# Retimed late Wo-head conversion, a later start for DMA row transposes, and reordered sync-queue prefetch and GpSimd new-key copy

A Trainium2 kernel in raw Bass, reviewed for correctness before it was run.

## The reference

~~~python
import numpy as np
import jax
import jax.numpy as jnp
def _softmax(x, axis=-1):
    return jax.nn.softmax(x, axis=axis)
def _gelu(x):
    return jax.nn.gelu(x, approximate=True)
def _silu(x):
    return jax.nn.silu(x)
def _sigmoid(x):
    return jax.nn.sigmoid(x)
def _layernorm(x, axis=-1, eps=1e-05):
    m = jnp.mean(x, axis=axis, keepdims=True)
    v = jnp.var(x, axis=axis, keepdims=True)
    return (x - m) / jnp.sqrt(v + eps)
def _scatter_add(tgt, idx, src, axis=0):
    return tgt.at[idx].add(src)
def _segment_sum(src, seg, n):
    return jax.ops.segment_sum(src, seg, n)
kernel_name = 'mk_cond_resid_d2_seqx_r8_8d8e6d'
def setup_inputs(seed: int=0):
    np.random.seed(seed)
    _w = jnp.asarray
    def _rec_inputs():
        import jax
        import jax.numpy as jnp
        _rk = jax.random.key(seed)
        x = -7.109e-05 + 0.9999 * jax.random.normal(jax.random.fold_in(_rk, 1), (32, 32, 512), jnp.float32)
        _lenS = 32 - jax.random.randint(jax.random.fold_in(_rk, 7), (32,), 0, max(1, 32 // 4) + 1, jnp.int32)
        _lenS2 = 32 - jax.random.randint(jax.random.fold_in(_rk, 8), (32,), 0, max(1, 32 // 4) + 1, jnp.int32)
        itok_B_0_30 = jax.random.randint(jax.random.fold_in(_rk, 11), (32,), 0, 31, jnp.int32)
        itok_Bx16_0_63 = jax.random.randint(jax.random.fold_in(_rk, 12), (32, 16), 0, 64, jnp.int32)
        itok_B_207_1644 = jax.random.randint(jax.random.fold_in(_rk, 13), (32,), 207, 1645, jnp.int32)
        return (x, itok_B_0_30, itok_Bx16_0_63, itok_B_207_1644)
    x, itok_B_0_30, itok_Bx16_0_63, itok_B_207_1644 = _rec_inputs()
    def _L0_cond_setup():
        import jax, jax.numpy as jnp
        import numpy as np
        B, C, D, T, S = (64, 32, 32, 512, 32)
        key = jax.random.key(seed)
        k1, k2, k3 = jax.random.split(key, 3)
        x = jax.random.normal(k1, (B, C, T), dtype=jnp.float32)
        subjects = jax.random.randint(k2, (B,), 0, S, dtype=jnp.int64)
        weights = jax.random.normal(k3, (S, C, D), dtype=jnp.float32) * (1.0 / np.sqrt(C))
        return {'x': x, 'subjects': subjects, 'weights': weights}
    _L0_cond_all = _L0_cond_setup()
    _L0_cond_in = {k: v for k, v in _L0_cond_all.items() if k in ('weights',)}
    del _L0_cond_all
    def _L1_cond_setup():
        import jax, jax.numpy as jnp
        import numpy as np
        B, S, HID = (4, 128, 512)
        D, HQ, HK = (128, 32, 8)
        PAGES, PSIZE, NPP = (64, 32, 16)
        THETA = 10000.0
        EPS = 1e-06
        SCALE = 1.0 / float(np.sqrt(D))
        def _rmsnorm(t, w):
            var = jnp.mean(t * t, axis=-1, keepdims=True)
            return t * jax.lax.rsqrt(var + EPS) * w
        def _rope(t, pos):
            inv_freq = 1.0 / THETA ** (jnp.arange(0, D, 2, dtype=jnp.float32) / D)
            freqs = pos[..., None].astype(jnp.float32) * inv_freq
            cos = jnp.cos(freqs)[:, :, None, :]
            sin = jnp.sin(freqs)[:, :, None, :]
            t1, t2 = (t[..., :D // 2], t[..., D // 2:])
            return jnp.concatenate([t1 * cos - t2 * sin, t2 * cos + t1 * sin], axis=-1)
        key = jax.random.key(seed)
        ks = jax.random.split(key, 10)
        x = jax.random.normal(ks[0], (B, S, HID), jnp.float32)
        Wq = jax.random.normal(ks[1], (HQ * D, HID), jnp.float32) * 0.02
        Wk = jax.random.normal(ks[2], (HK * D, HID), jnp.float32) * 0.02
        Wv = jax.random.normal(ks[3], (HK * D, HID), jnp.float32) * 0.02
        Wo = jax.random.normal(ks[4], (HID, HQ * D), jnp.float32) * 0.02
        q_norm_w = jax.random.uniform(ks[5], (D,), jnp.float32)
        k_norm_w = jax.random.uniform(ks[6], (D,), jnp.float32)
        k_cache = jax.random.normal(ks[7], (PAGES, PSIZE, HK, D), jnp.float32)
        v_cache = jax.random.normal(ks[8], (PAGES, PSIZE, HK, D), jnp.float32)
        block_table = jnp.arange(B * NPP, dtype=jnp.int32).reshape(B, NPP)
        cache_seqlens = jax.random.randint(ks[9], (B,), 0, 475).astype(jnp.int32)
        return dict(x=x, Wq=Wq, Wk=Wk, Wv=Wv, Wo=Wo, q_norm_w=q_norm_w, k_norm_w=k_norm_w, k_cache=k_cache, v_cache=v_cache, block_table=block_table, cache_seqlens=cache_seqlens)
    _L1_cond_all = _L1_cond_setup()
    _L1_cond_in = {k: v for k, v in _L1_cond_all.items() if k in ('Wq', 'Wk', 'Wv', 'Wo', 'q_norm_w', 'k_norm_w', 'k_cache', 'v_cache')}
    del _L1_cond_all
    return {'x': x, 'itok_B_0_30': itok_B_0_30, 'itok_Bx16_0_63': itok_Bx16_0_63, 'itok_B_207_1644': itok_B_207_1644, 'L0_cond_weights': _L0_cond_in['weights'], 'L1_cond_Wq': _L1_cond_in['Wq'], 'L1_cond_Wk': _L1_cond_in['Wk'], 'L1_cond_Wv': _L1_cond_in['Wv'], 'L1_cond_Wo': _L1_cond_in['Wo'], 'L1_cond_q_norm_w': _L1_cond_in['q_norm_w'], 'L1_cond_k_norm_w': _L1_cond_in['k_norm_w'], 'L1_cond_k_cache': _L1_cond_in['k_cache'], 'L1_cond_v_cache': _L1_cond_in['v_cache']}
def reference(x, itok_B_0_30, itok_Bx16_0_63, itok_B_207_1644, L0_cond_weights, L1_cond_Wq, L1_cond_Wk, L1_cond_Wv, L1_cond_Wo, L1_cond_q_norm_w, L1_cond_k_norm_w, L1_cond_k_cache, L1_cond_v_cache):
    import jax
    import jax.numpy as jnp
    def _L0_cond_ref(x, subjects, weights):
        import jax, jax.numpy as jnp
        import numpy as np
        B, C, D, T, S = (64, 32, 32, 512, 32)
        w = weights[subjects]
        return jnp.einsum('bct,bcd->bdt', x, w)
    def _L1_cond_ref(x, Wq, Wk, Wv, Wo, q_norm_w, k_norm_w, k_cache, v_cache, block_table, cache_seqlens):
        import jax, jax.numpy as jnp
        import numpy as np
        B, S, HID = (4, 128, 512)
        D, HQ, HK = (128, 32, 8)
        PAGES, PSIZE, NPP = (64, 32, 16)
        THETA = 10000.0
        EPS = 1e-06
        SCALE = 1.0 / float(np.sqrt(D))
        def _rmsnorm(t, w):
            var = jnp.mean(t * t, axis=-1, keepdims=True)
            return t * jax.lax.rsqrt(var + EPS) * w
        def _rope(t, pos):
            inv_freq = 1.0 / THETA ** (jnp.arange(0, D, 2, dtype=jnp.float32) / D)
            freqs = pos[..., None].astype(jnp.float32) * inv_freq
            cos = jnp.cos(freqs)[:, :, None, :]
            sin = jnp.sin(freqs)[:, :, None, :]
            t1, t2 = (t[..., :D // 2], t[..., D // 2:])
            return jnp.concatenate([t1 * cos - t2 * sin, t2 * cos + t1 * sin], axis=-1)
        bsz, seqlen, _ = x.shape
        q = jnp.einsum('bsd,ed->bse', x, Wq).reshape(bsz, seqlen, HQ, D)
        k = jnp.einsum('bsd,ed->bse', x, Wk).reshape(bsz, seqlen, HK, D)
        v = jnp.einsum('bsd,ed->bse', x, Wv).reshape(bsz, seqlen, HK, D)
        q = _rmsnorm(q, q_norm_w)
        k = _rmsnorm(k, k_norm_w)
        pos = cache_seqlens[:, None] + jnp.arange(seqlen)[None, :]
        q = _rope(q, pos)
        k = _rope(k, pos)
        L = NPP * PSIZE
        kc = k_cache[block_table].reshape(bsz, L, HK, D)
        vc = v_cache[block_table].reshape(bsz, L, HK, D)
        k_all = jnp.concatenate([kc, k], axis=1)
        v_all = jnp.concatenate([vc, v], axis=1)
        valid_c = jnp.arange(L)[None, :] < cache_seqlens[:, None]
        valid = jnp.concatenate([valid_c, jnp.ones((bsz, seqlen), dtype=bool)], axis=1)
        rep = HQ // HK
        k_all = jnp.repeat(k_all, rep, axis=2)
        v_all = jnp.repeat(v_all, rep, axis=2)
        scores = jnp.einsum('bqhd,bkhd->bhqk', q, k_all) * SCALE
        scores = jnp.where(valid[:, None, None, :], scores, -1e+30)
        probs = jax.nn.softmax(scores, axis=-1)
        o = jnp.einsum('bhqk,bkhd->bqhd', probs, v_all)
        o = o.reshape(bsz, seqlen, HQ * D)
        return jnp.einsum('bse,de->bsd', o, Wo)
    x = x + _L0_cond_ref(x, itok_B_0_30, L0_cond_weights)
    x = x + _L1_cond_ref(x, L1_cond_Wq, L1_cond_Wk, L1_cond_Wv, L1_cond_Wo, L1_cond_q_norm_w, L1_cond_k_norm_w, L1_cond_k_cache, L1_cond_v_cache, itok_Bx16_0_63, itok_B_207_1644)
    return x
_drawn_inputs = setup_inputs
def setup_inputs(seed=0):
    import zlib
    import numpy as np
    out = dict(_drawn_inputs(seed))
    spreads = {}
    factors = {'L1_cond_Wk': 51.442,
     'L1_cond_Wv': 63.273,
     'L1_cond_q_norm_w': 3.514,
     'L1_cond_k_norm_w': 49.187,
     'L1_cond_k_cache': 8.0,
     'L1_cond_v_cache': 8.0}
    for name, (base, spread) in spreads.items():
        noise = np.random.default_rng([zlib.crc32(name.encode()), seed]).standard_normal(out[name].shape)
        drawn = base * np.exp(spread * noise) if base else spread * noise
        out[name] = jnp.asarray(drawn.astype(out[name].dtype))
    for name, factor in factors.items():
        out[name] = (out[name] * factor).astype(out[name].dtype)
    return out
~~~

## The kernel before

This version passed the check below.

Parts that the change does not touch are left out, as marked.

~~~python
from contextlib import ExitStack
import numpy as np
import concourse.bass as bass
from concourse import mybir
F32 = mybir.dt.float32
F32R = mybir.dt.float32r
F16 = mybir.dt.float16
BF16 = mybir.dt.bfloat16
I32 = mybir.dt.int32
ALU = mybir.AluOpType
ACT = mybir.ActivationFunctionType
SP_ENGINE = mybir.EngineType.SP
AX_X = mybir.AxisListType.X
P = 128
B, SEQ, HID = 32, 32, 512
D, HQ, HK = 128, 32, 8
PAGES, PSIZE, NPP = 64, 32, 16
L = NPP * PSIZE
KEYS = L + SEQ
EPS = 1e-6
SCALE = 1.0 / float(np.sqrt(D))
MASKED = 2.0**117
HALF_D = D // 2
MASK_W = SEQ + L + SEQ
GB = P // SEQ
NG = B // GB
KC = HID // P
CH = 512
HPC = CH // D
SCALE_BITS = 14
P_SCALE = 2.0**SCALE_BITS
FLOOR_QK, FLOOR_V = 1e-12, 1e-14
BIGGEST = 1e38
TINY_X, TINY_W = 1e-12, 1e-24
SPLIT = 2 * PSIZE
BLK = HPC * SPLIT
NHALF = HK // HPC
NCH = L // P
TWO_PI = 2.0 * np.pi
# ... lines 40 to 42 left out
ROUND_MAGIC = 1.5 * 2.0**23
PI_BELOW = 3.1415925
def words(tile):
    return tile[:].bitcast(F32)
def build(nc, x, rows_in, table, l0_w, wq_t, wk_t, wv_t, wo_t, norms_in, kc_t, v_cache, wv,
          fixed_d, key_pos_d, out):
    persist = ExitStack()
    NKCH = PAGES // GB
    ROWS2 = 2 * P
    NWV = HK * D // ROWS2
    NWO = HQ // 2
    NSCAN = 2 * NKCH + NWV + NWO
    NSUM = NSCAN + NG
    NTOP = 5
    QS, KS, VS, WS = 0, 1, 2, 3
    def allocate(stack):
        def sb(name, shape, dt=F32):
            return stack.enter_context(nc.sbuf_tensor(name, shape, dt))
        def psum(name, shape):
            return stack.enter_context(nc.psum_tensor(name, shape, F32))
        return sb, psum
    def sem(name):
        return persist.enter_context(nc.semaphore(name))
    k_pages_t = nc.dram_tensor("k_pages_t", (PAGES, D, NHALF * BLK), F16).ap()
    k_new_t = nc.dram_tensor("k_new_t", (B, D, NHALF * BLK), F16).ap()
    q_t = nc.dram_tensor("q_t", (B, D, HK * BLK), F16).ap()
    v_pages = nc.dram_tensor("v_pages", (PAGES * PSIZE, HK * 2 * D), F16).ap()
    v_new = nc.dram_tensor("v_new", (B, SEQ, HK, 2 * D), F16).ap()
    rows_d = nc.dram_tensor("rows_d", (P, GB, HK, NG), F32).ap()
    x0_d = nc.dram_tensor("x0_d", (NG, P, HID), F32).ap()
# ... lines 73 to 75 left out
    tok_pos, inv_freq = fixed[:, P + GB:P + GB + 1], fixed[:, P + GB + 1:]
    page_ids = sb("page_ids", [1, B * NPP], I32)
    v_row = sb("v_row", [P, B * NCH], I32)
    bound = sb("bound", [P, 4])
# ... lines 80 to 102 left out
    cos_t = sb("cos_t", [P, NG, HALF_D])
    page_f = sb("page_f", [P, B * NPP])
    table_all = sb("table_all", [P, B * NPP], I32)
    w_gath = sb("w_gath", [P, NG, SEQ])
    w_diag = sb("w_diag", [P, NG, GB, SEQ])
# ... lines 108 to 117 left out
    NCS = 4
    c_stage = [sb(f"c_stage{i}", [P, 2 * HK * D], F16) for i in range(NCS)]
    NCN = 4
    c_nat = [sb(f"c_nat{i}", [P, HK * D]) for i in range(NCN)]
    NRT = 3
    rot = [sb(f"rot{i}", [P, 2, HPC, D]) for i in range(NRT)]
    NRP = 3
# ... lines 125 to 127 left out
    NSQ = 4
# ... lines 129 to 150 left out
    x_norm = sb("x_norm", [P, NG])
    w_sq = sb("w_sq", [P, HQ])
    w_sum = sb("w_sum", [P, HQ])
    w_inv = sb("w_inv", [P, HQ])
    w_root = sb("w_root", [P, HQ])
    w_eps = sb("w_eps", [P, HQ])
    row_part = sb("row_part", [P, HPC, HK, NG])
    NST = 8
    stage = [sb(f"stage{i}", [P, 4 * BLK], F16) for i in range(NST)]
    NPJ = 3
# ... lines 161 to 168 left out
    WO_LEAD, WO_LOAD = 3, 4
    NPR = 6
    for i in range(2):
        kt.append(sb(f"kt{i}", [P, (NPP + 1) * NHALF * BLK], F16))
        qt.append(sb(f"qt{i}", [P, HK, BLK], F16))
        if i == 1:
# ... lines 175 to 179 left out
            split_by = sb("split_by", [P, NPR])
            wo = sb("wo", [P, HQ + WO_LEAD, 2, HID], F16)
        vs.append(sb(f"vs{i}", [P, NCH, HK, 2, D], F16))
    NPT = 4
    pt = [sb(f"pt{i}", [P, 2 * NCH, P], F16) for i in range(NPT)]
    ptn = [sb(f"ptn{i}", [3 * SEQ, 2, 2, P], F16) for i in range(2)]
    QUARTER = HQ // GB
    ot_hi = sb("ot_hi", [P, HQ * GB * SEQ], F16)
    ot_lo = sb("ot_lo", [P, HQ * GB * SEQ], F16)
    result = [sb(f"result{i}", [P, HID]) for i in range(2)]
    ps_s = psum("ps_s", [P, 3 * CH])
    NTB = 2
# ... lines 192 to 222 left out
    d_vs = [sem(f"d_vs{i}") for i in range(2)]
    d_vn = [sem(f"d_vn{i}") for i in range(2)]
    d_wo = [sem(f"d_wo{k}") for k in range(HQ // WO_LOAD)]
    d_res = [sem(f"d_res{i}") for i in range(2)]
    d_out = [sem(f"d_out{i}") for i in range(2)]
    d_x0 = sem("d_x0")
    t_qk, v_max, a_exp = sem("t_qk"), sem("v_max"), sem("a_exp")
    v_mask, p_zero = sem("v_mask"), sem("p_zero")
    t_t, a_thi, v_tlo = sem("t_t"), sem("a_thi"), sem("v_tlo")
    t_tn, a_tnhi, v_tnlo, p_tncopy = sem("t_tn"), sem("a_tnhi"), sem("v_tnlo"), sem("p_tncopy")
    t_pv, t_pvn = sem("t_pv"), sem("t_pvn")
    d_pt = [sem(f"d_pt{i}") for i in range(NPT)]
    v_split, a_phi, v_plo = sem("v_split"), sem("a_phi"), sem("v_plo")
    v_rec, p_norm, a_mask = sem("v_rec"), sem("p_norm"), sem("a_mask")
    a_wohi, v_wolo, p_wosc, p_wolo = sem("a_wohi"), sem("v_wolo"), sem("p_wosc"), sem("p_wolo")
    a_othi, v_otlo, t_y, v_res = sem("a_othi"), sem("v_otlo"), sem("t_y"), sem("v_res")
    chunks = [("q", wq_t, c) for c in range(HK)] + [("k", wk_t, 0), ("k", wk_t, 1), ("v", wv_t, 0), ("v", wv_t, 1)]
    units = [(c, g) for c in range(len(chunks)) for g in range(NG)]
    NCK = len(chunks)
    NU = len(units)
    NN = NG * (HK + NHALF)
    LAG = 3
    NCONV = 2 * NKCH
    PAGES_AT, XSUM_AT, K_TABLE_AT = 13, 2, 49
    KEYS_AT, NEXT_KEYS_AT, PREFETCH, NEW_V_AT = 54, 80, 87, 93
    WO_LOADS = {84: 0, 86: 1, 88: 2, 91: 3}
    WO_WITH_KEYS = {1: (5,), 2: (6,), 3: (7,)}
    WO_EARLY, WO_EARLY_AT, LATE_PAIRS = 12, 87, 32
    WO_POOL = (WO_EARLY, WO_EARLY + LATE_PAIRS // 2)
    SCORES_AT = NU - 3
    TOP_STEP = 3
    K_BOUND, V_BOUND, W_BOUND = 11, 47, 80
    def mixed(convs, scans):
        n = len(convs) + len(scans)
        out, taken = [], 0
        for i in range(n):
            if (i + 1) * len(scans) // n > taken:
                out.append(("scan", scans[taken]))
                taken += 1
            else:
                out.append(("conv", convs[i - taken]))
        return out
    V_SCANS, WO_SCANS = list(range(NKCH, 2 * NKCH + NWV)), list(range(2 * NKCH + NWV, NSCAN))
    K_CONVS, V_CONVS = list(range(NKCH)), list(range(NKCH, NCONV))
    TASKS = ([("scan", n) for n in range(NKCH)] + [("scan", n) for n in V_SCANS[:7]] + mixed(K_CONVS, V_SCANS[7:])
             + [("scan", n) for n in WO_SCANS[:7]] + mixed(V_CONVS, WO_SCANS[7:]))
    PAIRS = 6
    TASK_AT = 1
    TASK_OF = {what: t for t, what in enumerate(TASKS)}
    TASK_IN = {u: [] for u in range(NU)}
    for t in range(len(TASKS)):
        TASK_IN[TASK_AT + t // 2 if t < 2 * PAIRS else TASK_AT + t - PAIRS].append(t)
    def scan_on_dve(n):
        return n % 3 == 2
    def scanned(eng, n):
        if scan_on_dve(n):
# ... lines 279 to 281 left out
    NQ = NG * HK
    TOP_COLS = (slice(0, 1), slice(1, 4), slice(4, 5))
# ... lines 284 to 294 left out
    TOPS = {K_BOUND: (0, ((0, 0, NKCH),), k_scanned),
# ... lines 296 to 306 left out
    def squares_in(u):
        c, g = units[u]
        if c == 0 and g < 2:
            return [(1, 2 * g), (1, 2 * g + 1)]
        n = c + 2
        return [(n, j) for j in {4: (0,), 5: (1,), 6: (2,), 7: (3,)}.get(g, ())] if n < HK else []
    def sum_in(u):
        c, g = units[u]
        return c + 1 if c + 1 < HK and g == (2 if c == 0 else 0) else None
    def high_in(u):
        c, g = units[u]
# ... lines 318 to 327 left out
        nat = c_nat[TASK_OF["conv", n] % NCN][:]
        if conv_kind(n)[0] == "k":
            return nat.rearrange("p (a f) -> p a f", f=P)
        return nat.rearrange("p (j d) -> p j d", d=D)
    def conv_dst(n, part):
        return c_stage[n % NCS][:].rearrange("p (j s d) -> p j s d", s=2, d=D)[:, :, part, :]
    def conv_scale(n):
        at = KS if conv_kind(n)[0] == "k" else VS
        return scale[:, at:at + 1]
    def staged(u):
        return stage[u % NST][:].rearrange("p (b s f) -> p b s f", b=GB, s=2)
    def turned(u):
        return ps_rt[u % 2][:].rearrange("p (b f) -> p b f", b=GB)
    def turned_head(u, j):
        return ps_rt[u % 2][:].rearrange("p (b j t) -> p b j t", b=GB, j=HPC)[:, :, j, :]
    def v_staged(u, part):
        return stage[u % NST][:].rearrange("p (j s d) -> p j s d", j=HPC, s=2)[:, :, part, :]
    NHB = B * NHALF
    NP2 = B * HK
    AHEAD, BEHIND = 3, 2
    STEPS = NP2 + HPC
    GSTEPS = GB * HK
    NBG = GB * NHALF
    def at(i, place):
        n, rest = divmod(i - place, HPC)
        return n if rest == 0 and 0 <= n < NHB else None
    TN, TNE, TNC, OE = HPC - 1, HPC - 1, HPC, HPC + 2
    DMA_FIRST, STAGED, T_THIRD = 39, 3, 28
    def by_dma(i):
        return DMA_FIRST <= i < NP2 and i % HPC == HPC - 1
    def dma_no(i):
        return sum(by_dma(h) for h in range(i))
    def pe_no(i):
        return i - dma_no(i)
    def landed(eng, i):
        eng.wait_ge(d_pt[i % NPT], 16 * sum(by_dma(h) for h in range(i % NPT, i + 1, NPT)))
    def split_rows(i, part):
        return wo[:, HQ + dma_no(i) % STAGED, part, :]
    def old_keys(i):
        return probs_of(i)[:, SEQ * (i % 2):SEQ * (i % 2) + L]
    def new_keys(i):
        return probs_of(i)[:, (1 - i % 2) * L:(1 - i % 2) * L + SEQ]
    def pt_part(i, part):
        return pt[i % NPT][:, NCH * part:NCH * (part + 1)].rearrange("p c r -> p (c r)")
    tjobs = []
    for i in range(NP2):
        if not by_dma(i):
            tjobs.append(("t", i))
        if at(i, TN) is not None:
            tjobs.append(("tn", at(i, TN)))
    tjob_no = {t: n for n, t in enumerate(tjobs)}
    t_banks = [0]
    for kind, i in tjobs[1:]:
        t_banks.append((t_banks[-1] + 1) % (3 if (i if kind == "t" else HPC * i + TN) < T_THIRD else NTB))
    def t_bank(kind, i):
        return (*ps_t, ps_y)[t_banks[tjob_no[kind, i]]]
    def held_by(n):
        return max((m for m in range(n) if t_banks[m] == t_banks[n]), default=-1)
    Y_AT = {r: (r + 1,) for r in range(-1, 3)} | {3: (4, 5), 4: (6, 7)} | {r: (r + 3,) for r in range(5, HQ - 3)}
    Y_LAST = {-1: range(0, 4), 0: range(4, 10), 1: range(10, 16), 2: range(16, HQ)}
    Y_OUT, Y_OUT_LAST = HQ - 3, 3
# ... lines 389 to 395 left out
    def y_out(i):
        g = y_group(i)
        return g if g >= 0 and i - GSTEPS * (g + 1) == (Y_OUT if g + 1 < NG else Y_OUT_LAST) else None
    def head_at(g, n):
        if g % 2 == 1:
            return n
        k, j = divmod(n, QUARTER)
        return HQ // NHALF * (k // NHALF) + NHALF * j + k % NHALF
    def head_tokens(tile, g, n):
        if g % 2 == 1:
            return tile[:].rearrange("p (m h) -> p m h", h=HQ)[:, :, n]
        k, j = divmod(n, QUARTER)
        return tile[:].rearrange("p (k m j) -> p k m j", k=GB, j=QUARTER)[:, k, :, j]
    def row_order(rows, g):
        return rows if g % 2 == 1 else rows.rearrange("(a t) h -> t a h", a=GB)
    FIRST = (NPP // 2, NPP // 2 - 1)
    def score_cols(i):
        return (CH - SEQ * FIRST[0], CH + SEQ * (NPP + 1 - FIRST[0]))[i % 2]
    def rows_of(i):
        b, j = divmod(i, HK)
        g, a = divmod(b, GB)
        return row_scale[:, a, j, g:g + 1]
    def mask_at(i):
        return SEQ * (1 - i % 2)
    def probs_of(i):
        return probs[:, (i % NPR) // 2, (i % 2) * KEYS:(i % 2 + 1) * KEYS]
    def col(tile, i):
        return tile[:, i % NPR:i % NPR + 1]
    def wo_words(first, count):
        return wo[:, first + WO_LEAD:first + WO_LEAD + count].rearrange("p n s f -> p (n s f)").bitcast(F32)
    def early_heads(u):
        first = 2 * (u - WO_EARLY_AT)
        return (first, first + 1) if 0 <= first < WO_EARLY else ()
    def late_head(i):
        if i >= LATE_PAIRS:
            n = WO_EARLY + LATE_PAIRS // 2 + i - LATE_PAIRS
        else:
            n = WO_EARLY + i // 2 if i % 2 == 1 else HQ
        return n if 0 <= i and n < HQ else None
    def on_pool(n):
        return n in range(*WO_POOL) and n % 4 == 3
    def by_pool(n):
        return max(0, min(n, WO_POOL[1]) - WO_POOL[0]) // 4
    def wo_done(eng, n):
        if n - by_pool(n) > 0:
            eng.wait_ge(v_wolo, n - by_pool(n))
        if by_pool(n) > 0:
            eng.wait_ge(p_wolo, by_pool(n))
    def ot_of(tile, n):
        b, h = divmod(n, NHALF)
        g, a = divmod(b, GB)
        if g % 2 == 1:
            return tile[:].rearrange("p (a t s h) -> p a s t h", a=GB, t=SEQ, s=NHALF)[:, a, h]
        return tile[:].rearrange("p (s q a j) -> p s q a j", s=NHALF, a=GB, j=QUARTER)[:, h, :, a]
    def evacuated(eng, n):
        if n < 0:
            return
        kind, i = tjobs[n]
        if kind == "t":
            eng.wait_ge(v_tlo, pe_no(i + 1))
        else:
            eng.wait_ge(v_tnlo, i + 1)
    def context(n):
        return ps_o[n % 2][:].rearrange("p (h t) -> p t h", t=SEQ if n // NBG % 2 == 1 else NHALF * SEQ)
    def all_stored(eng):
        for i in range(NST):
            eng.wait_ge(d_st[i], 16 * (NU // NST))
        converted(eng, NCONV)
    def converted(eng, n):
        for i in range(NCS):
            eng.wait_ge(d_cst[i], 16 * len(range(i, n, NCS)))
    with persist, nc.Block() as block:
        @block.sync
        def _(sp):
# ... lines 470 to 505 left out
            sp.wait_ge(d_gath[NG - 1], 16)
            sp.dma_start(table_all[:], table.rearrange("(a b) n -> a (b n)", a=1).to_broadcast((P, B * NPP))
                         ).then_inc(d_table, 16)
            sp.dma_start(key_pos[:], key_pos_d.to_broadcast((P, MASK_W))).then_inc(d_const2, 16)
            for n in range(NCN):
                load_c(n)
            def load_queries(b):
# ... lines 513 to 515 left out
                sp.dma_start(qt[s][:].rearrange("p j f -> p (j f)"), q_t[b]).then_inc(d_qt[s], 16)
                edge = kt[s][:].rearrange("p (a f) -> p a f", f=BLK)[:, 0:2 * NPP + 2:2 * NPP + 1, :]
                sp.dma_start(edge, k_new_t[b].rearrange("d (h f) -> d h f", h=NHALF)).then_inc(d_kt[s], 16)
            def load_pages(b, first, count):
                s = b % 2
                at = b * NPP + first
                _, pages = nc.values_load_multi_w_load_instructions(
                    page_ids[0:1, at:at + count], engines=[SP_ENGINE], min_val=0, max_val=PAGES - 1,
                    skip_runtime_bounds_check_because="page_ids is clamped to the pages on the vector engine")
                for pg, page in enumerate(pages):
                    to = BLK + (first + pg) * NHALF * BLK
# ... lines 527 to 539 left out
            for u in range(NU):
                c, g = units[u]
                if u == NG:
                    sp.wait_ge(v_x0, NG)
                    sp.dma_start(x0_d.rearrange("g p h -> p g h"), x0[:]).then_inc(d_x0, 16)
                if g == 0 and c + 2 < NCK:
                    load_w(c + 2)
                if LAG < u <= NN + LAG:
# ... lines 548 to 577 left out
                if u == KEYS_AT:
                    converted(sp, NKCH)
                    sp.wait_ge(v_rope, 4)
                    sp.wait_ge(v_vrow, 1)
                if KEYS_AT <= u < KEYS_AT + NPP:
                    load_pages(0, u - KEYS_AT, 1)
                if u == PREFETCH:
                    for i in range(NST):
# ... lines 586 to 588 left out
                if u == NEXT_KEYS_AT:
                    converted(sp, NCONV)
                if NEXT_KEYS_AT <= u < NEXT_KEYS_AT + NPP:
                    load_pages(1, u - NEXT_KEYS_AT, 1)
                if u in WO_LOADS:
                    wo_scanned(sp)
# ... lines 595 to 608 left out
                                 stage[un % NST][:]).then_inc(d_st[un % NST], 16)
            un = NU - 1
            cn, gn = units[un]
            sp.wait_ge(v_proj, un + 1)
            k = HPC * chunks[cn][2]
            sp.dma_start(v_new[GB * gn:GB * (gn + 1), :, k:k + HPC].rearrange("b t j f -> (b t) (j f)"),
                         stage[un % NST][:]).then_inc(d_st[un % NST], 16)
            def load_residual(g):
                if g >= 2:
                    sp.wait_ge(d_out[g % 2], 16 * (g // 2))
                sp.dma_start(result[g % 2][:], row_order(x0_d[g], g)).then_inc(d_res[g % 2], 16)
            def store_out(g):
                sp.wait_ge(v_res, g + 1)
                sp.dma_start(row_order(out[GB * g:GB * (g + 1)].rearrange("b s t -> (b s) t"), g), result[g % 2][:]
                             ).then_inc(d_out[g % 2], 16)
            all_stored(sp)
            sp.wait_ge(d_x0, 16)
            load_wo(len(WO_LOADS))
            load_new_v(1)
            def turn_rows(i):
                sp.wait_ge(v_plo, dma_no(i + 1))
                sp.wait_ge(t_pv, i - NPT + 1)
                sp.dma_start_transpose(pt[i % NPT][:], wo[:, HQ + dma_no(i) % STAGED].rearrange("p s f -> p (s f)")
                                       ).then_inc(d_pt[i % NPT], 16)
            def turn_last(i):
                if by_dma(i):
                    turn_rows(i)
            AHEAD_OF_TURN = 6
            for b in range(B):
                turn_last(HK * b + HPC - 1)
                if b + 2 < B:
                    load_queries(b + 2)
                    load_pages(b + 2, 0, AHEAD_OF_TURN)
                turn_last(HK * b + HK - 1)
                if b + 2 < B:
                    load_pages(b + 2, AHEAD_OF_TURN, NPP - AHEAD_OF_TURN)
                    load_new_v(b + 2)
                for k in WO_WITH_KEYS.get(b + 1, ()):
                    load_wo(k)
                g, a = divmod(b - GB, GB)
                if a == 1 and g >= 0:
                    if g >= 1:
                        store_out(g - 1)
                    load_residual(g)
            load_residual(NG - 1)
            store_out(NG - 2)
            store_out(NG - 1)
            for i in range(2):
                sp.wait_ge(d_out[i], 16 * NG // 2)
        @block.gpsimd
        def _(pool):
            pool.memset(minus_one[:], -1.0).then_inc(p_zero, 1)
            pool.memset(minus_half[:], -0.5).then_inc(p_zero, 1)
            pool.memset(ones_p[:], 1.0).then_inc(p_zero, 1)
            def gather_weights(g):
                pool.indirect_dma_start(w_gath[:, g, :], None, l0_w.rearrange("s c d -> (s c) d"),
                                        bass.IndirectOffsetOnAxis(ap=w_rows[:, g:g + 1], axis=0)
                                        ).then_inc(d_gath[g], 16)
            def token_scale(g):
                pool.wait_ge(a_xsq, g + 1)
                pool.tensor_scalar(x_sq[:, g:g + 1], x_sq[:, g:g + 1], TINY_X, 1.0, ALU.add, ALU.mult).then_inc(p_xadd, 1)
                pool.wait_ge(p_xadd, g + 1)
                pool.tensor_tensor(x_inv[:, g:g + 1], x_sq[:, g:g + 1], minus_half[:, 0:1], ALU.pow).then_inc(p_xinv, 1)
# ... lines 672 to 695 left out
            for u in range(NN):
                s = u % 2
                c, g = units[u]
                if u < NQ:
                    if c == 0 and g + 1 < NG:
                        token_scale(g + 1)
                    add_halves(u)
                    if sum_in(u) is not None:
                        weight_scale(sum_in(u))
                else:
# ... lines 706 to 716 left out
            V_SLOTS = (0, 1, 2, 3)
# ... lines 718 to 720 left out
                for c in chunks:
                    pool.indirect_dma_start(vs[b % 2][:, c].rearrange("p j s d -> p (j s d)"), None, v_pages,
                                            bass.IndirectOffsetOnAxis(
                                                ap=v_row[:, b * NCH + c:b * NCH + c + 1], axis=0)
                                            ).then_inc(d_vs[b % 2], 16)
            converted(pool, NCONV)
            pool.wait_ge(v_vrow, 1)
            pool.wait_ge(v_proj, NN)
            load_v(0, *range(NCH))
            def norm(i):
                pool.wait_ge(v_rec, i + 1)
                part = new_keys(i) if by_dma(i) else probs_of(i)
                pool.tensor_scalar(part, part, col(recip, i), 1.0, ALU.mult, ALU.mult).then_inc(p_norm, 1)
            def wo_low(n):
                pool.wait_ge(a_wohi, n + 1)
                pool.tensor_scalar(wo_words(n, 1), wo_words(n, 1), scale[:, WS:WS + 1], 1.0, ALU.mult, ALU.mult
                                   ).then_inc(p_wosc, 1)
                pool.wait_ge(p_wosc, by_pool(n) + 1)
                pool.tensor_tensor(wo[:, n, 1, :], wo_words(n, 1), wo[:, n, 0, :], ALU.subtract).then_inc(p_wolo, 1)
            def tn_copy(n, normed):
                pool.wait_ge(a_tnhi, n + 1)
                pool.wait_ge(p_norm, normed)
                pool.tensor_copy(ptn[n % 2][2 * SEQ:3 * SEQ], ptn[n % 2][0:SEQ]).then_inc(p_tncopy, 1)
                pool.wait_ge(p_tncopy, n + 1)
            norm(0)
            norm(1)
            for i in range(NP2 + 1):
                if i + 2 < NP2:
                    norm(i + 2)
                if at(i, TNC) is not None:
                    tn_copy(at(i, TNC), min(i + 3, NP2))
                if i == 0:
                    pool.wait_ge(d_vn[0], 48)
                if late_head(i - 1) is not None and on_pool(late_head(i - 1)):
                    wo_low(late_head(i - 1))
                if i == 0:
                    pool.wait_ge(t_proj, NU)
                if i < NCH:
                    load_v(1, i)
                b, rest = divmod(i - 2, HK)
                if rest in V_SLOTS and 2 <= b + 1 < B:
                    load_v(b + 1, V_SLOTS.index(rest))
        @block.scalar
        def _(act):
            def w_squares(c, j):
                act.wait_ge(d_w[c % 2], 16 * (c // 2 + 1))
                if c >= 1:
                    act.wait_ge(a_wsq, HPC * c + j)
                junk = angle[:].rearrange("p (k a) f -> p k (a f)", k=KC) if c >= 1 else w_head(wt_hi[0], j)
                act.activation(junk, w_head(w_nat[c % 2], j), ACT.Square,
                               accum_out=w_sq[:, HPC * c + j:HPC * c + j + 1]).then_inc(a_wsq, 1)
            def w_high(c, j):
                act.wait_ge(d_w[c % 2], 16 * (c // 2 + 1))
                if c < HK:
                    act.wait_ge(p_winv, c + 1)
                    act.activation(w_head(wt_hi[c % 2], j), w_head(w_nat[c % 2], j), ACT.Copy,
                                   scale=w_inv[:, HPC * c + j:HPC * c + j + 1]).then_inc(a_whi, 1)
                else:
# ... lines 779 to 803 left out
            def rows_hi(i):
                act.wait_ge(v_split, dma_no(i + 1))
                if dma_no(i) == 0:
                    wo_done(act, HQ)
                before = [h for h in range(i) if by_dma(h)][-STAGED:]
                if len(before) == STAGED:
                    landed(act, before[0])
                act.activation(split_rows(i, 0), old_keys(i), ACT.Copy, scale=col(split_by, i)).then_inc(a_phi, 1)
# ... lines 812 to 818 left out
            def ot_hi_of(n):
                act.wait_ge(t_pvn, n + 1)
                if n == 0:
                    all_stored(act)
                g, a = divmod(n // NHALF, GB)
                if g >= 1:
                    act.wait_ge(t_y, GB * (g - 1) + a + 1)
                act.activation(ot_of(ot_hi, n), context(n), ACT.Copy, scale=1.0 / P_SCALE).then_inc(a_othi, 1)
            def wo_high(n):
                act.wait_ge(d_wo[n // WO_LOAD], 16)
                if n == 0:
                    act.wait_ge(v_scale, 3)
                wo_done(act, max(0, n - WO_LEAD + 1))
                act.activation(wo[:, n, 0, :], wo_words(n, 1), ACT.Copy, scale=scale[:, WS:WS + 1]).then_inc(a_wohi, 1)
            for j in range(HPC):
# ... lines 834 to 845 left out
            for u in range(NU):
                c, g = units[u]
                if c == 0 and g + 1 < NG:
                    x_high(g + 1)
                act.wait_ge(t_proj, u + 1)
                if u < NN:
# ... lines 852 to 859 left out
                    last.then_inc(a_proj, 1)
                    if c == 0 and g + 1 < NG:
                        x_squares(g + 1)
                else:
# ... lines 864 to 885 left out
                for t in TASK_IN[u]:
                    kind, n = TASKS[t]
                    if kind == "scan" and not scan_on_dve(n):
                        act.wait_ge(d_c[t % NCN], 16 * (t // NCN + 1))
                        act.activation(c_nat[t % NCN][:], c_nat[t % NCN][:], ACT.Abs,
# ... lines 891 to 909 left out
            for i in range(STEPS):
                if at(i, OE) is not None:
                    ot_hi_of(at(i, OE))
                if at(i, TNE) is not None:
                    tn_hi(at(i, TNE))
                if by_dma(i + 2):
                    rows_hi(i + 2)
                if i < NP2 and not by_dma(i):
                    t_hi(i)
                if i + AHEAD < NP2:
                    exp(i + AHEAD)
                if late_head(i) is not None:
                    wo_high(late_head(i))
                b, rest = divmod(i, HK)
                if rest == 0 and 2 <= b + 1 < B:
                    make_mask(b + 1)
        @block.vector
        def _(dve):
# ... lines 928 to 940 left out
            def set_scale(cols, floor):
                link(dve.tensor_scalar(bound[:, cols], bound[:, cols], floor, BIGGEST, ALU.max, ALU.min))
                link(dve.tensor_scalar(power[:, cols].bitcast(I32), bound[:, cols].bitcast(I32), 0x7F800000, None,
                                       ALU.bitwise_and))
# ... lines 945 to 969 left out
            def reduce_tops(which, parts, done):
                done(dve)
                for col, first, last in parts:
                    dve.tensor_reduce(tops[:, col:col + 1], abs_sums[:, first:last], AX_X, ALU.max).then_inc(v_tops, 1)
            def spread_top(which):
                cols = TOP_COLS[which]
                n = cols.stop - cols.start
                dve.wait_ge(t_top, which + 1)
                link(dve.tensor_reduce(top_row[0:n, which:which + 1], ps_l0[0][0:n, P * which:P * (which + 1)], AX_X, ALU.max))
                dve.tensor_scalar(top_diag[0:n, cols], ident[0:n, 0:n], top_row[0:n, which:which + 1], None, ALU.mult
                                  ).then_inc(v_diag2, 1)
# ... lines 981 to 983 left out
            def masked_max(i):
# ... lines 985 to 993 left out
                dve.tensor_tensor_reduce(out=probs_of(i), in0=ps_s[:, score_cols(i):score_cols(i) + KEYS],
                                         in1=mask[(i // HK) % 2][:, mask_at(i):mask_at(i) + KEYS],
                                         scale=rows_of(i), scalar=3.0e38,
                                         op0=ALU.add, op1=ALU.min,
                                         accum_out=col(neg_max, i)).then_inc(v_max, 1)
            def row_recip(i):
# ... lines 1000 to 1056 left out
            link(dve.tensor_tensor(red_b[:], angle[:], turns[:], ALU.subtract))
            link(dve.tensor_scalar(red_b[:], red_b[:], PI_BELOW, -PI_BELOW, ALU.min, ALU.max))
            dve.tensor_scalar(red_a[:], red_a[:], PI_BELOW, -PI_BELOW, ALU.min, ALU.max).then_inc(v_ang, 1)
            l0_add(0)
            w_low(0, 0)
# ... lines 1062 to 1067 left out
            dve.wait_ge(d_norm, 16)
            link(dve.tensor_reduce(norm_sums[:, 0:1], norm_q[:], AX_X, ALU.max, apply_absolute_value=True))
            link(dve.tensor_scalar(bound[:, QS:QS + 1], norm_sums[:, 0:1], SCALE * float(np.sqrt(D)), None, ALU.mult))
            link(set_scale(slice(QS, QS + 1), FLOOR_QK))
# ... lines 1072 to 1077 left out
            for u in range(NU):
# ... lines 1079 to 1111 left out
                else:
                    dve.scalar_tensor_tensor(v_staged(u, 1), ps_proj[u % NPJ][:].rearrange("p (j d) -> p j d", j=HPC),
                                             scale[:, VS:VS + 1], v_staged(u, 0), ALU.mult, ALU.subtract
                                             ).then_inc(v_proj, 1)
                if c == 0 and g + 3 < NG:
                    l0_weights(g + 3)
                if c == 0 and g + 2 < NG:
                    l0_add(g + 2)
                if LAG <= u < NN + LAG:
                    un = u - LAG
                    dve.wait_ge(a_rthi, un + 1)
                    dve.tensor_tensor(staged(un)[:, :, 1], turned(un), staged(un)[:, :, 0], ALU.subtract
                                      ).then_inc(v_rtlo, 1)
                if sum_in(u) is not None:
                    weight_sum(sum_in(u))
                for n, j in high_in(u):
                    w_low(n, j)
                for t in TASK_IN[u]:
                    kind, n = TASKS[t]
                    if kind == "scan" and scan_on_dve(n):
                        dve.wait_ge(d_c[t % NCN], 16 * (t // NCN + 1))
                        dve.tensor_reduce(abs_sums[:, n:n + 1], c_nat[t % NCN][:], AX_X, ALU.max,
                                          apply_absolute_value=True).then_inc(v_scan, 1)
                    if kind == "conv":
# ... lines 1136 to 1149 left out
                if u == PAGES_AT:
                    dve.wait_ge(d_table, 16)
                    link(dve.tensor_scalar(page_f[:], table_all[:], 0.0, float(PAGES - 1), ALU.max, ALU.min))
                    dve.tensor_copy(page_ids[:], page_f[0:1, :])
                    for a in range(GB):
# ... lines 1155 to 1165 left out
                if u - 2 * TOP_STEP in TOPS:
# ... lines 1167 to 1169 left out
                    if which == 0:
                        link(dve.tensor_scalar(bound[:, KS:KS + 1], norm_sums[:, 1:2], float(np.sqrt(D)), top_all[:, 0:1],
                                               ALU.mult, ALU.max))
                        link(set_scale(slice(KS, KS + 1), FLOOR_QK))
                        dve.tensor_scalar(norm_k[:], norm_k[:], float(np.sqrt(D)), scale[:, KS:KS + 1],
                                          ALU.mult, ALU.mult).then_inc(v_scale, 1)
                    if which == 1:
                        link(dve.tensor_scalar(bound[:, VS:VS + 1], top_all[:, 3:4], top_all[:, 2:3], top_all[:, 1:2],
                                               ALU.mult, ALU.max))
                        set_scale(slice(VS, VS + 1), FLOOR_V).then_inc(v_scale, 1)
                    if which == 2:
# ... lines 1181 to 1192 left out
                if u == NN + 1:
# ... lines 1194 to 1200 left out
                    dve.tensor_tensor(row_part[:].rearrange("p j c g -> p (j c) g"),
                                      row_step.rearrange("p j (c g) -> p (j c) g", g=NG),
                                      x_norm[:].rearrange("p (a g) -> p a g", a=1).to_broadcast((P, HQ, NG)),
                                      ALU.mult).then_inc(v_scaled, 1)
                if u == K_TABLE_AT + 3:
# ... lines 1206 to 1210 left out
            for i in range(STEPS):
                if y_out(i) is not None:
                    add_residual(y_out(i))
                if by_dma(i + 2):
                    row_recip(i + 2)
                if i + AHEAD < NP2:
                    masked_max(i + AHEAD)
                if i + 2 < NP2 and not by_dma(i + 2):
                    row_recip(i + 2)
                if at(i, OE) is not None:
                    ot_lo_of(at(i, OE))
                if at(i, TNE) is not None:
                    tn_lo(at(i, TNE))
                if by_dma(i + 2):
                    rows_lo(i + 2)
                if i < NP2 and not by_dma(i):
                    t_lo(i)
                if late_head(i - 1) is not None and not on_pool(late_head(i - 1)):
                    wo_low(late_head(i - 1))
        @block.tensor
        def _(pe):
            def products(ps, pairs, first=True, last=True):
                for n, (a, b) in enumerate(pairs):
                    ins = pe.matmul(ps, a, b, start=first and n == 0, stop=last and n == len(pairs) - 1)
                return ins
            def l0(g):
# ... lines 1237 to 1252 left out
            def scores(i):
                b, jj = divmod(i, HK)
                s = b % 2
                if jj == 0:
                    pe.wait_ge(d_kt[s], 16 * (NPP + 1) * (b // 2 + 1))
                    pe.wait_ge(d_qt[s], 16 * (b // 2 + 1))
                if i >= 2:
# ... lines 1260 to 1263 left out
                c0, c1, c2 = score_cols(i), CH * (1 + e), score_cols(i) + KEYS
                parts = ((ps_s[:, c0:c1], 0, FIRST[e]), (ps_s[:, c1:c2], FIRST[e], NPP + 1))
                own, shared = parts[e], parts[1 - e]
                for n2, (a, b) in enumerate(((0, 0), (0, 1), (1, 0))):
# ... lines 1268 to 1400 left out
_INS = ["x", "itok_B_0_30", "itok_Bx16_0_63", "itok_B_207_1644", "L0_cond_weights", "L1_cond_Wq", "L1_cond_Wk",
# ... lines 1402 to 1429 left out
def kernel(**inputs):
# ... lines 1431 to 1435 left out
    for name, a in given:
        arrays[f"in_{name}"] = a
        args.append(nc.dram_tensor(f"in_{name}", a.shape, mybir.dt.from_np(a.dtype), kind="ExternalInput").ap())
    out = nc.dram_tensor("out_0", (B, SEQ, HID), F32, kind="ExternalOutput").ap()
# ... lines 1440 to 1443 left out
~~~

## The change

The change spreads the remaining twenty Wo heads over two of every five attention steps instead of crowding them before step 36, and gives GpSimd every fourth late head through the last one. DMA row transposes start later to match, because their staging rows reuse the tail of the Wo tile. On the sync queue each batch's key prefetch is split in halves around the two row transposes it lies between. On GpSimd the new-key copy is issued ahead of the next normalisation, so the tensor engine gets it sooner.

~~~diff
--- before.py
+++ after.py
@@ -246,10 +246,9 @@
     PAGES_AT, XSUM_AT, K_TABLE_AT = 13, 2, 49
     KEYS_AT, NEXT_KEYS_AT, PREFETCH, NEW_V_AT = 54, 80, 87, 93
     WO_LOADS = {84: 0, 86: 1, 88: 2, 91: 3}
     WO_WITH_KEYS = {1: (5,), 2: (6,), 3: (7,)}
-    WO_EARLY, WO_EARLY_AT, LATE_PAIRS = 12, 87, 32
-    WO_POOL = (WO_EARLY, WO_EARLY + LATE_PAIRS // 2)
+    WO_EARLY, WO_EARLY_AT = 12, 87
     SCORES_AT = NU - 3
     TOP_STEP = 3
     K_BOUND, V_BOUND, W_BOUND = 11, 47, 80
     def mixed(convs, scans):
@@ -351,9 +350,9 @@
     def at(i, place):
         n, rest = divmod(i - place, HPC)
         return n if rest == 0 and 0 <= n < NHB else None
     TN, TNE, TNC, OE = HPC - 1, HPC - 1, HPC, HPC + 2
-    DMA_FIRST, STAGED, T_THIRD = 39, 3, 28
+    DMA_FIRST, STAGED, T_THIRD = 52, 3, 28
     def by_dma(i):
         return DMA_FIRST <= i < NP2 and i % HPC == HPC - 1
     def dma_no(i):
         return sum(by_dma(h) for h in range(i))
@@ -426,17 +425,15 @@
     def early_heads(u):
         first = 2 * (u - WO_EARLY_AT)
         return (first, first + 1) if 0 <= first < WO_EARLY else ()
     def late_head(i):
-        if i >= LATE_PAIRS:
-            n = WO_EARLY + LATE_PAIRS // 2 + i - LATE_PAIRS
-        else:
-            n = WO_EARLY + i // 2 if i % 2 == 1 else HQ
-        return n if 0 <= i and n < HQ else None
+        k, r = divmod(i, 5)
+        n = WO_EARLY + 2 * k + r // 2
+        return n if i >= 0 and r in (1, 3) and n < HQ else None
     def on_pool(n):
-        return n in range(*WO_POOL) and n % 4 == 3
+        return n >= WO_EARLY and n % 4 == 3
     def by_pool(n):
-        return max(0, min(n, WO_POOL[1]) - WO_POOL[0]) // 4
+        return max(0, n - WO_EARLY) // 4
     def wo_done(eng, n):
         if n - by_pool(n) > 0:
             eng.wait_ge(v_wolo, n - by_pool(n))
         if by_pool(n) > 0:
@@ -632,17 +629,17 @@
                                        ).then_inc(d_pt[i % NPT], 16)
             def turn_last(i):
                 if by_dma(i):
                     turn_rows(i)
-            AHEAD_OF_TURN = 6
+            BETWEEN = 8
             for b in range(B):
-                turn_last(HK * b + HPC - 1)
+                turn_last(HK * b + HK - 1)
                 if b + 2 < B:
                     load_queries(b + 2)
-                    load_pages(b + 2, 0, AHEAD_OF_TURN)
-                turn_last(HK * b + HK - 1)
+                    load_pages(b + 2, 0, BETWEEN)
+                turn_last(HK * (b + 1) + HPC - 1)
                 if b + 2 < B:
-                    load_pages(b + 2, AHEAD_OF_TURN, NPP - AHEAD_OF_TURN)
+                    load_pages(b + 2, BETWEEN, NPP - BETWEEN)
                     load_new_v(b + 2)
                 for k in WO_WITH_KEYS.get(b + 1, ()):
                     load_wo(k)
                 g, a = divmod(b - GB, GB)
@@ -744,12 +741,12 @@
                 pool.wait_ge(p_tncopy, n + 1)
             norm(0)
             norm(1)
             for i in range(NP2 + 1):
+                if at(i, TNC) is not None:
+                    tn_copy(at(i, TNC), min(i + 2, NP2))
                 if i + 2 < NP2:
                     norm(i + 2)
-                if at(i, TNC) is not None:
-                    tn_copy(at(i, TNC), min(i + 3, NP2))
                 if i == 0:
                     pool.wait_ge(d_vn[0], 48)
                 if late_head(i - 1) is not None and on_pool(late_head(i - 1)):
                     wo_low(late_head(i - 1))
~~~

## The check

The check is the build for the chip, then a run in the instruction-level simulator with its race detector on. The run must end, and the outputs must be finite and agree with the reference within bounds. The ways it can end:

A. it passes
B. a data race: two accesses to the same memory (SBUF, PSUM or DRAM) that nothing orders, a PSUM bank conflict among them
C. a semaphore race: a wait that different increments can meet, or an increment or clear that is not ordered with a wait and can change what the wait sees
D. deadlock or hang: instructions wait on each other for ever, whether the build finds the cycle, the simulator stops, or the run times out
E. NaN or inf turns up in an output or on the way
F. wrong values: finite, but they differ from the reference by more than the check allows
G. a read of memory that was never written or still holds another tile's data, or an access out of bounds
H. the build refuses the kernel: no space, an operand or instruction that the hardware rules do not allow, or a check of the builder such as low-precision accumulation
I. the chip stops the program with an error

## The review, before the run

**Wo head schedule.** `late_head` gives i=1→12, 3→13, 6→14, 8→15, 11→16, and so on up to 46→30 and 48→31. Each head from 12 to 31 appears once, in increasing order. At i=-1 the remainder is 4, so nothing is issued.

GpSimd takes 15, 19, 23, 27 and 31. `by_pool(n) = max(0, n - WO_EARLY) // 4` gives 0 up to n=15, 1 at 16 and 5 at 32, so it counts exactly the pool heads below n. VectorE takes 12 early heads and 15 late ones. `wo_done(HQ)` therefore asks `v_wolo` ≥ 27 and `p_wolo` ≥ 5, and both totals are reached. The `p_wosc` wait of `by_pool(n) + 1` runs 1 to 5, matching the increments.

**Wo slots.** Raw head n sits in slot n+3. `wo_high(n)` overwrites slot n, the raw data of head n-3, after `wo_done(act, max(0, n - WO_LEAD + 1))`. The corrected counts still cover that head.

Heads 20, 24 and 28 are needed at ACT steps 21, 31 and 41. Their loads follow `load_new_v(2)`, `(3)` and `(4)`, which should clear near steps 10, 18 and 26. They never wait on the ACT step that needs them.

**Staging rows.** `split_rows` writes slots 32 to 34, the raw slots of heads 29 to 31. The first `by_dma` pair is 55, because 52 rounds up to the next i with i%4==3. `rows_hi(55)` runs at ACT step 53 and waits `wo_done(act, HQ)`. The last `wo_low` is head 31 on GpSimd at step 49, which needs ACT step 48. VectorE's low half follows through `a_phi`. The order is complete and has no cycle.

**Sync queue.** Turns are now 8b+7 and 8(b+1)+3, so every i≡3 mod 4 from 7 to 255 is covered once. Pair 3 is not a DMA pair, and 259 fails `i < NP2`.

Turn 8b+11 needs `v_plo` from VectorE step 8b+9 and `t_pv` ≥ 8b+8, about tensor step 8b+9. The second half of batch b+2's pages follows it. Those pages are first needed by scores(8b+16), near tensor step 8b+13, so nothing waits in a ring. The pages split 8 and 8, so all 16 still arrive and `d_kt` still gets 17 completions per batch. In the loop, `load_queries` still precedes every page write to the same `kt` slot.

Residual loads keep their place. `load_residual(6)` lands in b=29, before VectorE step 253. `store_out(5)` precedes `load_residual(7)`.

**DMA completion.** All DMA pairs use `d_pt[3]`. Turn i+4 waits for `t_pv` ≥ i+1, hence for pair i's landed data, so one transfer at a time counts on that semaphore. `landed` recomputes its total from `by_dma`.

**GpSimd order.** Before `norm(i + 2)` at step i, exactly i+2 norms have been issued, which matches `tn_copy(..., min(i + 2, NP2))`. At i=256 the cap gives 256. The copy waits for ACT step i-1's `tn_hi`. That depends on the new-key transpose of pairs i-4 to i-1, all already normalised. Nothing before it needs norm(i+2), so no ring forms.

**PSUM transpose banks.** Pairs 39, 43, 47 and 51 return to the tensor engine. `tjobs`, `t_banks`, `pe_no` and `held_by` are all derived from `by_dma`. Five jobs per four steps on two banks already occurred from step 28 to 38. `ps_y` is still a transpose bank only below `T_THIRD`.

**Numerics.** The affected pairs take the existing tensor-engine path; no new dtype or shape appears.

**Least trusted place.** The tensor engine's unshown wait on Wo heads for group 0. By `Y_AT` and `head_at`, head 16 is used at step 45, 28 at 51, 30 at 52 and 31 at 60. Their low halves finish at steps 12, 42, 47 and 49. A per-head wait has margin. A coarse wait for all heads at step 45 would block on work that needs later transposes. The old code already started output at step 31 with heads finishing at 36, so it cannot wait for all heads at the start, and a per-head wait is most likely.

Chances: A 0.87, B 0.02, C 0.01, D 0.05, E 0.005, F 0.02, G 0.01, H 0.01, I 0.005.

Forecast: A

## The result

The version failed with a data race.

~~~text
RaceCondition: Serialization hazard (Pool instruction with Q7 core 4 writing SBUF partitions 64-79 then Pool instruction with Q7 core 0 writing SBUF partitions 64-79): the earlier instruction is Pool instruction #292 and engine Pool is only synchronized with Pool instructions through #291 when the current instruction issues; two Q7 cores both reading, or both writing, the same 16 SBUF partitions at the same time can corrupt data and hang the Pool engine (seen on trn2 hardware). Make the Pool engine wait for the earlier instruction's completion before it issues the current one.
Earlier instruction:
I-5252 :  PL TensorTensor wait:S[p_wosc]>=2 out=[dt.float16@wo_set+19968:[[35840, 128], [1, 512]]] in=[dt.float32@wo_set+11264:[[17920, 128], [1, 512]], dt.float16@wo_set+19456:[[35840, 128], [1, 512]]] op=AluOpType.subtract  update:S[p_wolo]++1
Current instruction:
I-5259 :  PL TensorCopy wait:S[p_norm]>=22 out=[dt.float16@ptn0_set+32768:[[512, 32], [1, 512]]] in=[dt.float16@ptn0_set:[[512, 32], [1, 512]]]  update:S[p_tncopy]++1
~~~

## The repair

A later version passed the same check. Against the failing version:

~~~diff
--- before.py
+++ after.py
@@ -728,18 +728,19 @@
                 pool.wait_ge(v_rec, i + 1)
                 part = new_keys(i) if by_dma(i) else probs_of(i)
                 pool.tensor_scalar(part, part, col(recip, i), 1.0, ALU.mult, ALU.mult).then_inc(p_norm, 1)
             def wo_low(n):
                 pool.wait_ge(a_wohi, n + 1)
                 pool.tensor_scalar(wo_words(n, 1), wo_words(n, 1), scale[:, WS:WS + 1], 1.0, ALU.mult, ALU.mult
                                    ).then_inc(p_wosc, 1)
                 pool.wait_ge(p_wosc, by_pool(n) + 1)
                 pool.tensor_tensor(wo[:, n, 1, :], wo_words(n, 1), wo[:, n, 0, :], ALU.subtract).then_inc(p_wolo, 1)
+                pool.wait_ge(p_wolo, by_pool(n) + 1)
             def tn_copy(n, normed):
                 pool.wait_ge(a_tnhi, n + 1)
                 pool.wait_ge(p_norm, normed)
                 pool.tensor_copy(ptn[n % 2][2 * SEQ:3 * SEQ], ptn[n % 2][0:SEQ]).then_inc(p_tncopy, 1)
                 pool.wait_ge(p_tncopy, n + 1)
             norm(0)
             norm(1)
             for i in range(NP2 + 1):
                 if at(i, TNC) is not None:
~~~

## Why

The race lies between two GpSimd instructions, and their waits identify both.

**Earlier instruction.** It is the `tensor_tensor` in `wo_low`, with `wait:S[p_wosc]>=2`. That wait is `by_pool(n) + 1`, so `by_pool(n)` is 1. With `max(0, n - WO_EARLY) // 4` and pool heads 15, 19, 23, 27 and 31, this is head 19. `late_head` gives 12 + 2·3 + 3//2 = 19 at i = 18, so GpSimd runs `wo_low(19)` at step 19.

**Current instruction.** It is `tn_copy`, with `wait:S[p_norm]>=22`. Since `normed` is `min(i + 2, NP2)`, i is 20. `at(20, TNC)` gives n = 4, which uses `ptn0`, as in the message.

**What the wait covers.** The GpSimd code order is: step 19 issues `norm(21)`, then `wo_low(19)`, then its V loads. Step 20 begins with `tn_copy(4, 22)`. The 22nd norm is `norm(21)`, and it was issued before `wo_low(19)`. Inside `wo_low`, the wait on `p_wosc` covers only the `tensor_scalar`. That fits "synchronized with Pool instructions through #291". The `tensor_tensor`, #292, increments `p_wolo`, and GpSimd waits for that nowhere before the copy.

**Why it matters.** `tensor_copy(ptn[n % 2][2 * SEQ:3 * SEQ], ptn[n % 2][0:SEQ])` moves rows from partitions 0–31 to 64–95. By the message, core 0 writes partitions 64–79 there, while core 4 writes the same partitions for `wo_low`. The bytes differ (`wo` and `ptn0`), but the check concerns partitions shared by two cores. The Trainium skill's "GPSIMD Engine Reference" says that consecutive Pool instructions do not hold the eight cores back against each other.

**Which edits cause it.** Before the change, `norm(i + 2)` came first and the copy waited for `min(i + 3, NP2)`. At every copy, the last norm waited for followed any `wo_low` of earlier steps. By the message's way of counting, waiting for that later Pool instruction also covered the earlier ones. The new order lowers the wait by one norm and removes that cover for the step just before a copy. The new head schedule then puts work there. Pool heads now run at steps 9, 19, 29, 39 and 49, and copies run at multiples of 4. Steps 19 and 39 directly precede a copy; the other three have a later norm in between that the copy waits for.

In the old schedule pool heads ran at steps 8, 16, 24 and 32, each followed by several norms before the next copy. By this count the new order with the old schedule, or the new schedule with the old order, would still be covered (not run). Step 39 with the copy at step 40 should meet the same hazard (not run, since the first report ended the run).

**The repair.** Its single added line, `pool.wait_ge(p_wolo, by_pool(n) + 1)`, stands at the end of `wo_low`. For head 19 it waits for `p_wolo` ≥ 2, which only that head's `tensor_tensor` can complete. No later GpSimd instruction issues before that write has finished on all cores. This is a real completion wait, so it cures the hazard, and it covers head 27 as well. The new schedule, the DMA start, the sync-queue order and the earlier `tn_copy` all stay, and that version passed.

**Not settled.** Restoring the old norm order would probably also pass, but it was not run. The lines left out of `load_v` could hold waits, but the message shows that none of them ordered #292.

## On a chip

Possibly: the tool message says that two Q7 cores writing the same 16 partitions at once can corrupt data and hang the Pool engine, "seen on trn2 hardware". The skill's GPSIMD page supports the missing order, since a core may start the next instruction while others still work on the last, but its measured case is a stale read, not two writers. Whether these two instructions would in fact overlap in time on a chip is not shown.

## The review in hindsight

The step that fell short is in "GpSimd order": "Before `norm(i + 2)` at step i, exactly i+2 norms have been issued, which matches `tn_copy(..., min(i + 2, NP2))`." The count is right, but the step checked only that the waits can be met and that "no ring forms". It took for granted that the lowered wait still ordered everything it used to order.

The copy's data comes from `tn_hi`, so `pool.wait_ge(p_norm, normed)` supplies no data to it. Its visible effect is to bring GpSimd up to date with its own earlier instructions before a copy that moves rows from partitions 0–31 to 64–95. Asking which GpSimd instructions follow `norm(i + 1)` and precede the copy would have turned up the `wo_low` call of the step before, which is `wo_low(late_head(i - 2))` counted from the copy's step i. The review worked out `late_head` for the schedule but, of the heads that GpSimd takes, placed only head 31, at step 49. Placing heads 19 and 27 gives steps 19 and 39, each directly before a copy step.

The place named as least trusted, the tensor engine's wait on Wo heads, had no part in the failure.

## What to carry to other kernels

When a wait is lowered or an instruction moves ahead of the one whose completion it waited for, list every instruction on the same engine that the old wait covered and the new one does not. On GpSimd, do this for any copy whose input and output lie in different partitions: check that it has a completion wait or an explicit drain behind earlier GpSimd work in which another core reads partitions that the copy reads, or writes partitions that it writes, even where the tensors are different, and that later GpSimd work of that kind waits for the copy. Place the rescheduled work step by step against such copies, since only some trips may fall in the gap. A wait on the first half of a two-instruction sequence says nothing about the second half.
